# A change to a kernel

A Trainium2 kernel in raw Bass. Each change is traced through the code before it is run; then its result is given, and at the end why.

## The inputs

From the reference program:

~~~python
kernel_name = 'mk_xattn_ffn_d2_seqx_r4_3a98b7'
~~~

The reference program's inputs, by name, type and shape:

~~~text
x: float32 [4, 512, 512]
ctx_2048: float32 [4, 512, 512]
mask_BxS2_bk0: bool [4, 512]
L0_ffn_gate_w: float32 [1408, 512]
L0_ffn_up_w: float32 [1408, 512]
L0_ffn_down_w: float32 [512, 1408]
L0_ffn_gate_s: float32 [1408]
L0_ffn_up_s: float32 [1408]
L0_ffn_down_s: float32 [512]
L1_ffn_w_gate: float32 [2048, 512]
L1_ffn_w_up: float32 [2048, 512]
L1_ffn_w_down: float32 [512, 2048]
~~~

## The kernel

This version passes the check below. Parts that the changes do not touch are left out, as marked.

~~~python
import concourse.bass as bass
from concourse import mybir
from contextlib import ExitStack
T, D, B, S2 = 2048, 512, 4, 512
I0, I1 = 1408, 2048
P = 128
NT = T // P
TPB = NT // B
KD = D // P
C0, C1 = I0 // P, I1 // P
FP8_MAX, ACT_FLOOR, W_FLOOR = 448.0, 1e-4, 1e-6
Q_EPS, LN_EPS = 1e-5, 1e-5
ROUND_INT = 1.5 * 2.0 ** 23
ROUND_E4M3 = 1.5 * 2.0 ** 20
E4M3_LEAST = 2.0 ** -6
EXPONENT = 0x7F800000
MASKED = -1e30
ISQ_D, ISQ_I1 = float(D) ** -0.5, float(I1) ** -0.5
SM_SCALE = float(D) ** -0.5
def fused_blocks(nc, x, ctx_t, ctx_n, mask, gate_t, up_t, down_t, gate_s, up_s, down_s,
                 wg_t, wu_t, wd_t, had16, had128, eye, half, out):
    fp32, bf16, fp16 = mybir.dt.float32, mybir.dt.bfloat16, mybir.dt.float16
    i32, u8 = mybir.dt.int32, mybir.dt.uint8
    ALU = mybir.AluOpType
    ACT = mybir.ActivationFunctionType
    AX = mybir.AxisListType
    RMAX, RADD = bass.bass_isa.ReduceOp.max, bass.bass_isa.ReduceOp.add
    with ExitStack() as ctx:
        def sb(name, shape, dt=fp32):
            return ctx.enter_context(nc.sbuf_tensor(name, shape, dt))
        def sem(name):
            return ctx.enter_context(nc.semaphore(name))
        X = sb("X", [P, NT, D])
        H16 = sb("H16", [P, P], fp16)
        H128 = sb("H128", [P, P])
        I32 = sb("I32", [P, P])
        I16 = sb("I16", [P, P], bf16)
        mhalf = sb("mhalf", [P, 1])
# ... lines 39 to 62 left out
        KB = 256
        arena = sb("arena", [P, 161 * KB])
        def cut(kb, words, dt=fp32):
            a = arena[:, int(kb * KB):int(kb * KB) + words]
            return a if dt == fp32 else a.bitcast(dt)
        gW = cut(0, 2816, fp16).rearrange("p (k i) -> p k i", k=KD)
        uW = cut(11, 2816, fp16).rearrange("p (k i) -> p k i", k=KD)
# ... lines 70 to 79 left out
        a_q = [cut(120 + 2 * u, 512) for u in range(2)]
        a_xdq = [cut(124 + 2 * u, 512) for u in range(2)]
        a_xT = [cut(128 + 2 * u, 512).rearrange("p (k m) -> p k m", k=KD) for u in range(2)]
        w1a = [cut(132 + 6 * u, 1536).rearrange("p (w m) -> p w m", w=3) for u in range(2)]
# ... lines 84 to 102 left out
        HA = [cut(82 + 8 * u, 2048) for u in range(2)]
        HB = cut(98, 2048)
        HC = [cut(106 + 8 * u, 2048) for u in range(2)]
        hT = cut(122, 2048).rearrange("p (c m) -> p c m", c=C1)
        Y = cut(130, 2048)
# ... lines 108 to 123 left out
        ps = ctx.enter_context(nc.psum_tensor("ps", [P, 8, 512], fp32))
        def bank(i):
            return ps[:, i, :]
        def bank4(i):
            return ps[:, i, :].rearrange("p (k m) -> p k m", k=4)
        x_in = [sem(f"x_in{e}") for e in range(B)]
        cT_in, const_in, row_in, had_in = [sem(f"cT_in{e}") for e in range(B)], sem("const_in"), sem("row_in"), sem("had_in")
# ... lines 131 to 139 left out
        for g in "abcd":
            st_step[g], st_rstd[g] = sem(g + "_stat"), sem(g + "_rstd")
        a_xn_r, a_smalls, a_v_r, a_round, a_q_r, a_xdq_r, a_tp, a_xT_r, a_mm, a_add = (
            sem("a_" + n) for n in ("xn_ready", "smalls", "v_ready", "rounding", "q_ready", "xdq_ready", "transposed", "xT_ready", "product", "added"))
        b_xn_r, b_tp, b_xh_r, b_xl_r, b_gu, b_sil_r, b_h_r, b_hh_r, b_hl_r, b_dn, b_scaled, b_add = (
# ... lines 145 to 157 left out
        def tile_of(t, j):
            return t[:, bass.ds(j, 1), :].rearrange("p a d -> p (a d)")
        def wait(eng, s, v):
            if not isinstance(v, int) or v > 0:
                eng.wait_ge(s, v)
        def tiles(eng, body, lead, lag, start=None, peel=0):
            first = max(lag + 2 + lag % 2, peel)
            end = NT - max(lead, 1)
            end -= end % 2
            for k in range(-lead if start is None else start, first):
                body(k, k % 2)
            with eng.Fori(first // 2, end // 2) as pair:
                for u in range(2):
                    body(2 * pair + u, u)
            for k in range(end, NT + lag):
                body(k, k % 2)
        def blocks(t, e):
            return t[:, e, :, :].rearrange("p k (n m) -> p (k n) m", m=P)
        def flat(t, e):
            return t[:, e, :, :].rearrange("p k m -> p (k m)")
        def spread(t, e):
            return t[:, e, :].unsqueeze(2).to_broadcast([P, 16, P])
        def on(j):
            return not isinstance(j, int) or 0 <= j < NT
        block = ctx.enter_context(nc.Block())
        w1_src = [w.rearrange("(k p) i -> p k i", p=P) for w in (wg_t, wu_t)] + [wd_t.rearrange("(c p) n -> p c n", p=P)]
        def w1_chunk(n):
            if n < 8:
                return w1_src[n // 4][:, n % 4, :]
            return w1_src[2][:, 4 * (n - 8):4 * (n - 8) + 4, :]
        @block.sync
        def _(sp):
# ... lines 190 to 194 left out
            def w1a_load(k):
                if k >= 2:
                    sp.wait_ge(w1a_done, 3 * (k - 1))
                for i in range(2):
                    sp.dma_start(w1a[k % 2][:, i, :], w1_src[i][:, k // 4, D * (k % 4):D * (k % 4) + D]).then_inc(w1a_in[k % 2], 16)
                sp.dma_start(w1a[k % 2][:, 2, :], w1_src[2][:, k, :]).then_inc(w1a_in[k % 2], 16)
            for k in range(NT):
                w1a_load(k)
            sp.wait_ge(a_add, NT)
            sp.wait_ge(bc_sb, 1)
            sp.wait_ge(w1a_done, 3 * NT)
            for n in range(12):
                if n >= 2:
                    sp.wait_ge(w1_done, n - 1)
                sp.dma_start(w1raw[n % 2], w1_chunk(n)).then_inc(w1_in[n % 2], 16)
                if n == 0:
                    sp.dma_start(mrow.bitcast(i32), mask).then_inc(mask_in, 16)
            sp.wait_ge(w1_done, 12)
            for e in range(B):
                if e == 1:
                    sp.wait_ge(b_add, NT)
                if e:
                    sp.wait_ge(ctx2_in, 32 * e)
                for t, src in enumerate((ctx_t, ctx_n)):
                    sp.dma_start(ctxs[:, B - 1 - e, t, :, :], src[e].rearrange("(k p) m -> p k m", p=P)).then_inc(ctx2_in, 16)
            for j in range(0, NT, TPB):
                sp.wait_ge(d_add, j + TPB)
                sp.dma_start(out_v[:, j:j + TPB, :], X[:, j:j + TPB, :]).then_inc(out_done, 16)
            sp.wait_ge(out_done, 16 * B)
        @block.gpsimd
        def _(pool):
            def root(g, j, u):
                pool.wait_ge(st_step[g], 4 * j + 4)
                nc.gpsimd.tensor_tensor(rstd[:, u, :], ve[:, u, :], mhalf[:, :], ALU.pow).then_inc(st_rstd[g], 1)
            def maxima(e):
                pool.wait_ge(c_amax, e + 1)
                nc.gpsimd.partition_all_reduce(cmxa[:, e, :], cmx[:, e, :], P, RMAX).then_inc(c_all, 1)
            def context_rounding(e, step):
                if step == 0:
                    pool.wait_ge(c_step, 6 * e + 6)
                else:
                    pool.wait_ge(c_round, 2 * e + 1)
                nc.gpsimd.tensor_tensor(flat(wdq, e), flat(wdq, e), flat(ctxT, e), (ALU.add, ALU.subtract)[step]).then_inc(c_round, 1)
            pool.wait_ge(const_in, 32)
            maxima(0)
            for k in range(-2, NT):
                if 0 <= k < B - 1:
                    maxima(k + 1)
                if k + 2 < NT:
                    root("a", k + 2, k % 2)
                if k >= 0:
                    pool.wait_ge(a_round, 3 * k + 3)
                    wait(pool, a_xdq_r, 4 * k - 4)
                    nc.gpsimd.tensor_tensor(a_q[k % 2], a_t[k % 2], a_grid[k % 2], ALU.subtract).then_inc(a_q_r, 1)
                if k == 1:
                    for dst, src in ((gW, gate_t.rearrange("(k p) i -> p k i", p=P)), (uW, up_t.rearrange("(k p) i -> p k i", p=P)),
                                     (dW, down_t.rearrange("(c p) n -> p c n", p=P))):
                        pool.dma_start(dst, src).then_inc(w0_in, 16)
                if -1 <= k < 2 * B - 1:
                    context_rounding((k + 1) // 2, (k + 1) % 2)
            for j in range(TPB):
                root("b", j, j % 2)
            pool.wait_ge(prep, 1)
            nc.gpsimd.partition_all_reduce(wtot[:, :], wsum[:, :], P, RADD).then_inc(prep, 1)
            with pool.Fori(TPB // 2, NT // 2) as pair:
                for u in range(2):
                    root("b", 2 * pair + u, u)
            tiles(pool, lambda k, u: on(k) and root("c", k, u), 0, 0)
            def butterfly(j, u, s):
                src, dst = (HA[u], HB, HA[u], HB)[s], (HB, HA[u], HB, HC[u])[s]
                if s == 0:
                    pool.wait_ge(d_h_r, 4 * j + 4)
                wait(pool, d_bf, 4 * j + s)
                wait(pool, d_bfs, 4 * j + s)
                if s == 3:
                    wait(pool, d_htp, 4 * j - 4)
                a, b = (t.rearrange("p (a t w) -> p a t w", t=2, w=P << s) for t in (src, dst))
                nc.gpsimd.tensor_tensor(b[:, :, 1, :], a[:, :, 0, :], a[:, :, 1, :], ALU.subtract).then_inc(d_bfs, 1)
            def narrow_butterfly(j, u):
                pool.wait_ge(d_xn_r, j + 1)
                wait(pool, d_tp, j - 1)
                for s, (src, dst) in enumerate(((d_xn[u], d_xm), (d_xm, d_xb[u]))):
                    wait(pool, d_xb_r, 4 * j + 2 * s)
                    a, b = (t.rearrange("p (a t w) -> p a t w", t=2, w=P << s) for t in (src, dst))
                    nc.gpsimd.tensor_tensor(b[:, :, 0, :], a[:, :, 0, :], a[:, :, 1, :], ALU.add).then_inc(d_xb_r, 1)
                    nc.gpsimd.tensor_tensor(b[:, :, 1, :], a[:, :, 0, :], a[:, :, 1, :], ALU.subtract).then_inc(d_xb_r, 1)
            def d_body(k, u):
                if on(k - 1):
                    butterfly(k - 1, 1 - u, 0)
                if on(k + 2):
                    root("d", k + 2, u)
                if on(k - 1):
                    for s in range(1, 4):
                        butterfly(k - 1, 1 - u, s)
                if on(k + 2):
                    narrow_butterfly(k + 2, u)
            tiles(pool, d_body, 2, 1)
        def bf_bank(i):
            return ps[:, i, :].bitcast(bf16).rearrange("p (c m) -> p c m", c=8)
        qT_bank = ps[:, 4, 0:256].bitcast(bf16).rearrange("p (k m) -> p k m", k=KD)
        def used(c, n):
            return n - 1 if c >= 2 else (n, n - 2)[c]
        @block.scalar
        def _(act):
            for dst, src in ((I32[:, :], eye), (mhalf[:, :], half)):
                act.dma_start(dst, src).then_inc(const_in, 16)
            for dst, src in ((gs[:, :], gate_s), (us[:, :], up_s), (ds_row[:, :], down_s)):
                act.dma_start(dst, src).then_inc(row_in, 16)
            def context_scaled(e):
                act.wait_ge(c_step, 6 * e + 4)
                for b in range(16):
                    nc.scalar.activation(flat(wdq, e)[:, b * P:b * P + P], flat(ctxT, e)[:, b * P:b * P + P], ACT.Copy,
                                         scale=cinv[:, e, b:b + 1]).then_inc(c_scaled, 1)
            def context_back(e):
                act.wait_ge(c_round, 2 * e + 2)
                for b in range(16):
                    nc.scalar.activation(flat(wdq, e)[:, b * P:b * P + P], flat(wdq, e)[:, b * P:b * P + P], ACT.Copy,
                                         scale=csd[:, e, b:b + 1]).then_inc(wdq_r, 1)
            def b_evac(g, t):
                act.wait_ge(b_tp, 4 * g + t + 1)
                if t == 0:
                    wait(act, b_gu, C0 * g)
                nc.scalar.activation(xhT[:, :, t * P:t * P + P], bank4(4 + t % 2), ACT.Copy).then_inc(b_xh_r, 1)
            def a_body(k, u):
                if on(k + 1):
                    w = 1 - u
                    act.wait_ge(a_smalls, 5 * (k + 1) + 5)
                    wait(act, a_round, 3 * k)
                    for b in range(KD):
                        nc.scalar.activation(a_v[w][:, b * P:b * P + P], a_xn[w][:, b * P:b * P + P], ACT.Copy,
                                             scale=a_sm[:, w, 3, b:b + 1]).then_inc(a_v_r, 1)
                if on(k):
                    act.wait_ge(a_q_r, k + 1)
                    wait(act, a_tp, k - 1)
                    for b in range(KD):
                        nc.scalar.activation(a_xdq[u][:, b * P:b * P + P], a_q[u][:, b * P:b * P + P], ACT.Copy,
                                             scale=a_sm[:, u, 4, b:b + 1]).then_inc(a_xdq_r, 1)
                    if isinstance(k, int) and 1 <= k < B:
                        context_scaled(k)
                    if isinstance(k, int) and k % 2 == 1 and 3 <= k < 2 * B:
                        context_back(k // 2)
                    act.wait_ge(a_tp, k + 1)
                    wait(act, a_mm, k - 1)
                    nc.scalar.activation(a_xT[u], bank4(u), ACT.Copy).then_inc(a_xT_r, 1)
                    if isinstance(k, int) and k == 0:
                        context_back(0)
                    if isinstance(k, int) and k == NT - 1:
                        b_evac(0, 0)
                        b_evac(0, 1)
                    act.wait_ge(w1a_in[u], 48 * (k // 2) + 48 if isinstance(k, int) else 24 * (k - u) + 48)
                    for i in range(3):
                        nc.scalar.activation(w1a[u][:, i, :], w1a[u][:, i, :], ACT.Abs,
                                             accum_out=wabs[:, i, bass.ds(k, 1)]).then_inc(w1a_done, 1)
            context_scaled(0)
            tiles(act, a_body, 1, 0, peel=2 * B)
            def b_high(g, c):
                act.wait_ge(b_h_r, C0 * g + c + 1)
                if c == 0:
                    wait(act, b_dn, 4 * g)
                nc.scalar.activation(hh[:, c, :], b_h[c % 2], ACT.Copy).then_inc(b_hh_r, 1)
            def b_group(g, last):
                for c in range(C0):
                    n = C0 * g + c
                    act.wait_ge(b_gu, n + 1)
                    wait(act, b_h_r, used(c, n))
                    nc.scalar.activation(b_sil[c % 2], bank(2 * (c % 2)), ACT.Silu, scale=gs[:, c:c + 1]).then_inc(b_sil_r, 1)
                    if c >= 1:
                        b_high(g, c - 1)
                b_high(g, C0 - 1)
                if not last:
                    for t in range(4):
                        b_evac(g + 1, t)
            b_evac(0, 2)
            b_evac(0, 3)
            act.wait_ge(row_in, 48)
            b_group(0, False)
            with act.Fori(1, 3) as g:
                b_group(g, False)
            b_group(3, True)
            def d_high(j):
                act.wait_ge(d_tp, j + 1)
                wait(act, d_f, j)
                nc.scalar.activation(d_xh, bank4(4), ACT.Copy).then_inc(d_xh_r, 1)
            def d_round(j, u):
                act.wait_ge(d_fsm, 6 * j + 6)
                wait(act, d_q_r, j)
                nc.scalar.activation(d_r, bank(5), ACT.Copy, bias=ROUND_INT, scale=f_sm[:, u, 3:4]).then_inc(d_fr, 1)
            def d_quantized(j, u):
                act.wait_ge(d_qtp, j + 1)
                wait(act, d_gu, 4 * j - 4)
                nc.scalar.activation(d_qT[u], qT_bank, ACT.Copy).then_inc(d_qT_r, 1)
            def c_body(k, u):
                w = 1 - u
                if on(k + 1):
                    act.wait_ge(c_tp, k + 2)
                    wait(act, c_sc, k)
                    nc.scalar.activation(c_xT[w], bank4(4 + w), ACT.Copy).then_inc(c_xT_r, 1)
                if on(k - 1):
                    act.wait_ge(c_ptp, k)
                    wait(act, c_ro, k - 2)
                    nc.scalar.activation(c_pT[w], bank4(w), ACT.Copy).then_inc(c_pT_r, 1)
                if on(k):
                    act.wait_ge(c_neg, 2 * k + 2)
                    wait(act, c_ptp, k - 1)
                    wait(act, c_norm, 2 * k - 2)
                    nc.scalar.activation(c_p[u], bank(2 + u), ACT.Exp, bias=c_sm[:, u, 1:2], scale=SM_SCALE,
                                         accum_out=c_sm[:, u, 2:3]).then_inc(c_p_r, 1)
                if isinstance(k, int) and k == NT - 1:
                    d_high(0)
            tiles(act, c_body, 1, 1)
            def d_silu(k, u, n):
                i = 4 * k + n
                act.wait_ge(d_gu, i + 1)
                wait(act, d_h_r, i - 1)
                nc.scalar.activation(d_sil[n % 2], bank(2 * (n % 2)), ACT.Silu, scale=f_sm[:, u, 4:5]).then_inc(d_sil_r, 1)
            def d_body(k, u):
                w = 1 - u
                front, mid, back, out_part = on(k + 1), on(k), on(k - 2), on(k - 3)
                if mid:
                    d_silu(k, u, 0)
# ... lines 415 to 424 left out
                if back:
                    for n in range(4):
                        act.wait_ge(d_htp, 4 * (k - 2) + n + 1)
                        if n == 0:
                            wait(act, d_y, 4 * (k - 2))
                        nc.scalar.activation(hT[:, 4 * n:4 * n + 4, :], bank4(6 + n % 2), ACT.Copy).then_inc(d_hT_r, 1)
                if mid:
                    d_silu(k, u, 2)
# ... lines 433 to 452 left out
            d_quantized(0, 0)
            tiles(act, d_body, 1, 3, start=0)
        @block.vector
        def _(dve):
            V = nc.vector
            def stats(g, j, u):
                s = st_step[g]
                wait(dve, s, 4 * j - 4)
                wait(dve, st_rstd[g], j - 1)
                V.bn_stats(bn[:, u, :], tile_of(X, j)).then_inc(s, 1)
                dve.wait_ge(s, 4 * j + 1)
                V.memset(carrier[:, u:u + 1], 0.0).then_inc(s, 1)
                V.bn_aggr(mv[:, u, :], bn[:, u, :]).then_inc(s, 1)
                dve.wait_ge(s, 4 * j + 3)
                V.tensor_scalar(ve[:, u, :], mv[:, u, 1:2], LN_EPS, None, ALU.add).then_inc(s, 1)
            def norm(g, j, u, dst, ready):
                dve.wait_ge(st_rstd[g], j + 1)
                V.tensor_scalar(dst, tile_of(X, j), mv[:, u, 0:1], rstd[:, u, :], ALU.subtract, ALU.mult).then_inc(ready, 1)
            dve.wait_ge(const_in, 32)
            V.tensor_copy(I16[:, :], I32[:, :]).then_inc(eye16, 1)
            def context_amax(e):
                dve.wait_ge(cT_in[e], 16)
                V.tensor_reduce(cmx[:, e, :], blocks(ctxT, e), AX.X, ALU.max, apply_absolute_value=True).then_inc(c_amax, 1)
            def context_scales(e):
                n = 6 * e
                dve.wait_ge(c_all, e + 1)
                V.tensor_scalar(csafe[:, e, :], cmxa[:, e, :], W_FLOOR, None, ALU.max).then_inc(c_step, 1)
                dve.wait_ge(c_step, n + 1)
                V.reciprocal(cinv[:, e, :], csafe[:, e, :]).then_inc(c_step, 1)
                V.tensor_scalar(csd[:, e, :], csafe[:, e, :], 1.0 / FP8_MAX, None, ALU.mult).then_inc(c_step, 1)
                dve.wait_ge(c_step, n + 3)
                V.tensor_scalar(cinv[:, e, :], cinv[:, e, :], FP8_MAX, None, ALU.mult).then_inc(c_step, 1)
            def context_grid(e):
                dve.wait_ge(c_scaled, 16 * e + 16)
                grid = flat(ctxT, e)
                V.tensor_scalar(grid.bitcast(i32), flat(wdq, e).bitcast(i32), EXPONENT, None, ALU.bitwise_and).then_inc(c_step, 1)
                dve.wait_ge(c_step, 6 * e + 5)
                V.tensor_scalar(grid, grid, E4M3_LEAST, ROUND_E4M3, ALU.max, ALU.mult).then_inc(c_step, 1)
            def a_scales(j, u):
                n = 5 * j
                a, safe, inv, to8, back = (a_sm[:, u, i, :] for i in range(5))
                dve.wait_ge(a_xn_r, j + 1)
                V.tensor_reduce(a, a_xn[u].rearrange("p (b m) -> p b m", m=P), AX.X, ALU.max,
                                apply_absolute_value=True).then_inc(a_smalls, 1)
                dve.wait_ge(a_smalls, n + 1)
                V.tensor_scalar(safe, a, ACT_FLOOR, None, ALU.max).then_inc(a_smalls, 1)
                dve.wait_ge(a_smalls, n + 2)
                V.reciprocal(inv, safe).then_inc(a_smalls, 1)
                V.tensor_scalar(back, safe, 1.0 / FP8_MAX, None, ALU.mult).then_inc(a_smalls, 1)
                dve.wait_ge(a_smalls, n + 4)
                V.tensor_scalar(to8, inv, FP8_MAX, None, ALU.mult).then_inc(a_smalls, 1)
            def a_rounding(j, u):
                n = 3 * j
                dve.wait_ge(a_v_r, 4 * j + 4)
                wait(dve, a_round, n)
                V.tensor_scalar(a_pow.bitcast(i32), a_v[u].bitcast(i32), EXPONENT, None, ALU.bitwise_and).then_inc(a_round, 1)
                dve.wait_ge(a_round, n + 1)
                wait(dve, a_q_r, j - 1)
                V.tensor_scalar(a_grid[u], a_pow, E4M3_LEAST, ROUND_E4M3, ALU.max, ALU.mult).then_inc(a_round, 1)
                dve.wait_ge(a_round, n + 2)
                V.tensor_tensor(a_t[u], a_v[u], a_grid[u], ALU.add).then_inc(a_round, 1)
            def mask_rows():
                dve.wait_ge(mask_in, 16)
                V.tensor_reduce(vrow[:, :], mrow[:, :].rearrange("p (e m) -> p e m", e=B), AX.X, ALU.max).then_inc(prep0, 1)
                V.tensor_scalar(mbias[:, :], mrow[:, :], 1.0, -MASKED, ALU.subtract, ALU.mult).then_inc(prep0, 1)
            def b_stats(g, t):
                stats("b", 4 * g + t, t % 2)
            def b_norm(g, t):
                wait(dve, b_tp, 4 * g + t - 3)
                norm("b", 4 * g + t, t % 2, b_xn[t], b_xn_r)
            def b_low(g, t):
                j = 4 * g + t
                dve.wait_ge(b_xh_r, j + 1)
                V.tensor_tensor(xlT[:, :, t * P:t * P + P], bank4(4 + t % 2), xhT[:, :, t * P:t * P + P],
                                ALU.subtract).then_inc(b_xl_r, 1)
            def a_body(k, u):
                w = 1 - u
                number = isinstance(k, int)
                if number and k == 3:
                    dve.wait_ge(bc_ps, 1)
                    V.tensor_copy(ds_bc[:, :], bank(7)).then_inc(bc_sb, 1)
                if number and 0 <= k < B - 1:
                    context_amax(k + 1)
                if number and 1 <= k < B:
                    context_scales(k)
                if number and 1 < k <= B:
                    dve.wait_ge(x_in[k - 1], 16)
                if on(k + 2):
                    stats("a", k + 2, u)
                if number and k == -2:
                    context_scales(0)
                if on(k):
                    a_rounding(k, u)
                if on(k + 1):
                    wait(dve, a_v_r, 4 * k)
                    wait(dve, a_xdq_r, 4 * k)
                    norm("a", k + 1, w, a_xn[w], a_xn_r)
                    a_scales(k + 1, w)
                if on(k - 2):
                    dve.wait_ge(a_mm, k - 1)
                    V.tensor_tensor(tile_of(X, k - 2), tile_of(X, k - 2), bank(2 + u), ALU.add).then_inc(a_add, 1)
                if number and k == NT:
                    b_low(0, 0)
                    b_low(0, 1)
                if number and -1 <= k < B and k:
                    context_grid(max(k, 0))
                if number and k == NT - 1:
                    b_stats(0, 0)
                    for t in range(4):
                        if t < 3:
                            b_stats(0, t + 1)
                        b_norm(0, t)
            V.memset(one_f[:, :], 1.0).then_inc(prep0, 1)
            V.memset(one_bf[:, :], 1.0).then_inc(prep0, 1)
            context_amax(0)
            dve.wait_ge(x_in[0], 16)
            tiles(dve, a_body, 2, 2)
            b_low(0, 2)
            b_low(0, 3)
            dve.wait_ge(w1a_done, 3 * NT)
            V.tensor_reduce(wsum[:, :], wabs[:, :, :], AX.X, ALU.add).then_inc(prep, 1)
            dve.wait_ge(prep, 2)
            V.tensor_scalar(wscale[:, :], wtot[:, :], 1.0 / (D * I1), Q_EPS, ALU.mult, ALU.max).then_inc(prep, 1)
            dve.wait_ge(prep, 3)
            V.tensor_scalar(thr[:, :], wscale[:, :], 0.5, None, ALU.mult).then_inc(prep, 1)
            V.tensor_scalar(nthr[:, :], wscale[:, :], -0.5, None, ALU.mult).then_inc(prep, 1)
            def h_low(g, c):
                dve.wait_ge(b_hh_r, C0 * g + c + 1)
                if c == 0:
                    wait(dve, b_dn, 4 * g)
                V.tensor_tensor(hl[:, c, :], b_h[c % 2], hh[:, c, :], ALU.subtract).then_inc(b_hl_r, 1)
            def round_weights(n, u, i):
                dve.wait_ge(w1_in[u], (n - u) * 8 + 16)
                wait(dve, w1_done, n - 1)
                V.tensor_scalar(b_mark[u], w1raw[u], nthr[:, bass.ds(i, 1)], None, ALU.is_lt).then_inc(w1_mark, 1)
                dve.wait_ge(w1_mark, n + 1)
                V.scalar_tensor_tensor(W1[:, bass.ds(n, 1), :].rearrange("p a w -> p (a w)"), w1raw[u], thr[:, bass.ds(i, 1)],
                                       b_mark[u], ALU.is_gt, ALU.subtract).then_inc(w1_done, 1)
            def d_norm(j, u):
                wait(dve, d_xb_r, 4 * j - 4)
                norm("d", j, u, d_xn[u], d_xn_r)
            def d_low(j):
                dve.wait_ge(d_xh_r, j + 1)
                V.tensor_tensor(d_xl, bank4(4), d_xh, ALU.subtract).then_inc(d_xl_r, 1)
            def d_quantize(j):
                dve.wait_ge(d_fr, j + 1)
                wait(dve, d_qtp, j)
                V.tensor_scalar(d_q, d_r, ROUND_INT, None, ALU.subtract).then_inc(d_q_r, 1)
            def front_scales(j, u):
                n = 6 * j
                c = [f_sm[:, u, i:i + 1] for i in range(6)]
                dve.wait_ge(d_f, j + 1)
                wait(dve, d_h_r, 4 * j - 4)
                wait(dve, d_fr, j - 1)
                V.tensor_reduce(c[0], bank(5), AX.X, ALU.max, apply_absolute_value=True).then_inc(d_fsm, 1)
                dve.wait_ge(d_fsm, n + 1)
                V.tensor_scalar(c[1], c[0], ISQ_D, Q_EPS, ALU.mult, ALU.max).then_inc(d_fsm, 1)
                dve.wait_ge(d_fsm, n + 2)
                V.reciprocal(c[2], c[1]).then_inc(d_fsm, 1)
                V.tensor_scalar(c[4], c[1], 1.0 / 127.0, wscale[:, 0:1], ALU.mult, ALU.mult).then_inc(d_fsm, 1)
                V.tensor_scalar(c[5], c[1], 1.0 / 127.0, wscale[:, 1:2], ALU.mult, ALU.mult).then_inc(d_fsm, 1)
                dve.wait_ge(d_fsm, n + 3)
                V.tensor_scalar(c[3], c[2], 127.0 * ISQ_D, None, ALU.mult).then_inc(d_fsm, 1)
            def c_body(k, u):
                w = 1 - u
                if on(k + 2):
                    stats("c", k + 2, u)
                if on(k - 1):
                    dve.wait_ge(c_p_r, k)
                    wait(dve, c_add, k - 2)
                    V.reciprocal(c_sm[:, w, 3:4], c_sm[:, w, 2:3]).then_inc(c_norm, 1)
                    e = (k - 1) // 4
                    dve.wait_ge(c_norm, 2 * k - 1)
                    V.tensor_tensor(c_sm[:, w, 4:5], c_sm[:, w, 3:4], valid[:, bass.ds(e, 1)], ALU.mult).then_inc(c_norm, 1)
                if on(k + 2):
                    wait(dve, c_tp, k + 1)
                    norm("c", k + 2, u, c_xn[u], c_xn_r)
                if on(k):
                    dve.wait_ge(c_sc, k + 1)
                    wait(dve, c_p_r, k - 1)
                    V.tensor_reduce(c_sm[:, u, 0:1], bank(2 + u), AX.X, ALU.max, negate=True).then_inc(c_neg, 1)
                    dve.wait_ge(c_neg, 2 * k + 1)
                    V.tensor_scalar(c_sm[:, u, 1:2], c_sm[:, u, 0:1], SM_SCALE, None, ALU.mult).then_inc(c_neg, 1)
                if isinstance(k, int) and k == NT - 1:
                    d_low(0)
                if isinstance(k, int) and k == NT:
                    d_quantize(0)
                if on(k - 1):
                    dve.wait_ge(c_norm, 2 * k)
                    dve.wait_ge(c_ro, k)
                    V.scalar_tensor_tensor(tile_of(X, k - 1), bank(6 + w), c_sm[:, w, 4:5], tile_of(X, k - 1),
                                           ALU.mult, ALU.add).then_inc(c_add, 1)
                if isinstance(k, int) and k == NT - 2:
                    stats("d", 0, 0)
                    stats("d", 1, 1)
                    d_norm(0, 0)
                    d_norm(1, 1)
                if isinstance(k, int) and k == NT - 1:
                    front_scales(0, 0)
            def b_group(g, last):
                for c in range(C0):
# ... lines 654 to 658 left out
                    if c >= 1:
                        h_low(g, c - 1)
                    if not last:
                        if c in (1, 3, 5, 7):
                            b_stats(g + 1, c // 2)
                        if c in (2, 4, 6, 8):
                            b_norm(g + 1, c // 2 - 1)
                            round_weights(4 * g + c // 2 - 1, (c // 2 - 1) % 2, g)
                    if c == 9 and isinstance(g, int) and g == 0:
                        mask_rows()
                h_low(g, C0 - 1)
                if not last:
                    b_low(g + 1, 0)
                    b_low(g + 1, 1)
                for t in range(4):
                    if t in (1, 2) and not last:
                        b_low(g + 1, t + 1)
                    j = 4 * g + t
# ... lines 677 to 691 left out
            b_group(3, True)
            tiles(dve, c_body, 2, 1, start=0)
            def d_hidden(k, u, n):
                i = 4 * k + n
                dve.wait_ge(d_sil_r, i + 1)
                if n == 0:
                    wait(dve, d_bf, 4 * k - 4)
                    wait(dve, d_bfs, 4 * k - 4)
                V.scalar_tensor_tensor(HA[u][:, D * n:D * n + D], bank(2 * (n % 2) + 1), f_sm[:, u, 5:6], d_sil[n % 2],
                                       ALU.mult, ALU.mult).then_inc(d_h_r, 1)
            def butterfly(j, u, s):
                src, dst = (HA[u], HB, HA[u], HB)[s], (HB, HA[u], HB, HC[u])[s]
                if s == 0:
                    dve.wait_ge(d_h_r, 4 * j + 4)
                wait(dve, d_bf, 4 * j + s)
                wait(dve, d_bfs, 4 * j + s)
                if s == 3:
                    wait(dve, d_htp, 4 * j - 4)
                a, b = (t.rearrange("p (a t w) -> p a t w", t=2, w=P << s) for t in (src, dst))
                V.tensor_tensor(b[:, :, 0, :], a[:, :, 0, :], a[:, :, 1, :], ALU.add).then_inc(d_bf, 1)
            def back_scales(j, u):
# ... lines 713 to 715 left out
                for i in range(4):
                    dve.wait_ge(d_Y_r, 4 * j + i + 1)
                    V.tensor_reduce(c[i], Y[:, D * i:D * i + D], AX.X, ALU.max, apply_absolute_value=True).then_inc(d_ysm, 1)
                dve.wait_ge(d_ysm, n + 4)
                V.tensor_reduce(c[4], y_sm[:, u, 0:4], AX.X, ALU.max).then_inc(d_ysm, 1)
                dve.wait_ge(d_ysm, n + 5)
                V.tensor_scalar(c[5], c[4], ISQ_I1, Q_EPS, ALU.mult, ALU.max).then_inc(d_ysm, 1)
                dve.wait_ge(d_ysm, n + 6)
                V.reciprocal(c[6], c[5]).then_inc(d_ysm, 1)
# ... lines 725 to 727 left out
            def d_body(k, u):
                w = 1 - u
                front, mid, bfly, back, out_part = on(k + 1), on(k), on(k - 1), on(k - 2), on(k - 3)
                early = isinstance(k, int) and 0 <= k < 3
                if out_part:
                    j = k - 3
                    for i in range(2):
                        part = slice(1024 * i, 1024 * i + 1024)
                        dve.wait_ge(d_yr, 2 * j + i + 1)
                        wait(dve, d_yqtp, 2 * j)
                        V.tensor_scalar(yq[:, part], yr[:, part], ROUND_INT, None, ALU.subtract).then_inc(d_yq_r, 1)
                if mid:
                    d_hidden(k, u, 0)
                if early:
                    d_hidden(k, u, 1)
                    d_low(k + 1)
                    front_scales(k + 1, w)
                if bfly:
                    butterfly(k - 1, w, 0)
                if on(k + 2):
                    stats("d", k + 2, u)
                if mid and not early:
                    d_hidden(k, u, 1)
                if bfly:
                    butterfly(k - 1, w, 1)
                if on(k + 2):
                    d_norm(k + 2, u)
                if out_part:
                    dve.wait_ge(d_dn, j + 1)
                    V.scalar_tensor_tensor(tile_of(X, j), bank(5), y_sm[:, w, 8:9], tile_of(X, j),
                                           ALU.mult, ALU.add).then_inc(d_add, 1)
                if front and not early:
                    d_low(k + 1)
                    front_scales(k + 1, w)
                if mid:
                    d_hidden(k, u, 2)
                if bfly:
                    butterfly(k - 1, w, 2)
                if front:
                    d_quantize(k + 1)
                if back:
                    back_scales(k - 2, u)
                if mid:
                    d_hidden(k, u, 3)
                if bfly:
                    butterfly(k - 1, w, 3)
            tiles(dve, d_body, 2, 3, start=0)
        @block.tensor
        def _(pe):
            M = nc.tensor.matmul
            def transposes(dst, src, eye_sb, done):
                for b in range(KD):
                    last = nc.tensor.transpose(dst[:, b, :], src[:, b * P:b * P + P], eye_sb)
                last.then_inc(done, 1)
            def b_transpose(g, t):
                j = 4 * g + t
                pe.wait_ge(b_xn_r, j + 1)
                wait(pe, b_xl_r, j - 1)
                transposes(bank4(4 + t % 2), b_xn[t], I32[:, :], b_tp)
            def a_body(k, u):
                pe.wait_ge(a_xdq_r, 4 * k + 4)
                wait(pe, a_xT_r, k - 1)
                transposes(bank4(u), a_xdq[u], I32[:, :], a_tp)
                if isinstance(k, int) and k == NT - 1:
                    b_transpose(0, 0)
                    b_transpose(0, 1)
                pe.wait_ge(a_xT_r, k + 1)
                wait(pe, a_add, k - 1)
                pe.wait_ge(wdq_r, 16 * (k // 4) + 16)
                for b in range(KD):
                    last = M(bank(2 + u), a_xT[u][:, b, :],
                             wdq[:, bass.ds(k // 4, 1), b, :].rearrange("p a m -> p (a m)"), start=(b == 0), stop=(b == KD - 1))
                last.then_inc(a_mm, 1)
                if isinstance(k, int) and k == 0:
                    pe.wait_ge(prep0, 2)
                    pe.wait_ge(row_in, 48)
                    M(bank(7), one_f[:, :], ds_row[:, :], start=True, stop=True).then_inc(bc_ps, 1)
            pe.wait_ge(const_in, 32)
            tiles(pe, a_body, 0, 0)
            def d_transpose(j, u):
                pe.wait_ge(d_xb_r, 4 * j + 4)
                wait(pe, d_qT_r, j)
                transposes(bank4(4), d_xb[u], I32[:, :], d_tp)
            def d_transform(j):
                pe.wait_ge(had_in, 32)
                pe.wait_ge(d_xl_r, j + 1)
                wait(pe, d_add, j - 3)
                for b in range(KD):
                    for part in (d_xh, d_xl):
                        last = M(bank(5)[:, b * P:b * P + P], part[:, b, :], H16[:, :],
                                 start=(part is d_xh), stop=(part is d_xl))
                last.then_inc(d_f, 1)
            def d_quantized(j):
                pe.wait_ge(d_q_r, j + 1)
                transposes(qT_bank, d_q, I16[:, :], d_qtp)
            def c_body(k, u):
                w = 1 - u
                if on(k + 1):
                    pe.wait_ge(c_xn_r, k + 2)
                    wait(pe, c_xT_r, k)
                    transposes(bank4(4 + w), c_xn[w], I32[:, :], c_tp)
                if isinstance(k, int) and k == 1:
                    pe.wait_ge(bc_sb, 2)
                    pe.wait_ge(b_scaled, NT)
                if on(k - 1):
                    pe.wait_ge(c_p_r, k)
                    wait(pe, c_pT_r, k - 2)
                    transposes(bank4(w), c_p[w], I32[:, :], c_ptp)
                if on(k):
                    e = k // 4
                    pe.wait_ge(ctx2_in, 32 * e + 32)
                    pe.wait_ge(c_xT_r, k + 1)
                    wait(pe, c_p_r, k - 1)
                    M(bank(2 + u), one_bf[:, :], mbias[:, bass.ds(S2 * e, S2)], start=True, stop=False)
                    for b in range(KD):
                        last = M(bank(2 + u), c_xT[u][:, b, :],
                                 ctxs[:, bass.ds(B - 1 - e, 1), 0, b, :].rearrange("p a m -> p (a m)"), start=False, stop=(b == KD - 1))
                    last.then_inc(c_sc, 1)
                if isinstance(k, int) and k == NT - 1:
                    pe.wait_ge(c_xT_r, NT)
                    d_transpose(0, 0)
                if on(k - 1):
                    e = (k - 1) // 4
                    pe.wait_ge(c_pT_r, k)
                    wait(pe, c_add, k - 2)
                    for b in range(KD):
                        last = M(bank(6 + w), c_pT[w][:, b, :],
                                 ctxs[:, bass.ds(B - 1 - e, 1), 1, b, :].rearrange("p a m -> p (a m)"), start=(b == 0), stop=(b == KD - 1))
                    last.then_inc(c_ro, 1)
                if isinstance(k, int) and k == NT - 1:
                    d_transform(0)
            def b_group(g, last_group):
                pe.wait_ge(b_xl_r, 4 * g + 4)
                for c in range(C0):
                    wait(pe, b_h_r, used(c, C0 * g + c))
# ... lines 863 to 867 left out
                    last.then_inc(b_gu, 1)
                if not last_group:
                    b_transpose(g + 1, 0)
                    b_transpose(g + 1, 1)
                for t in range(4):
                    if t in (1, 2) and not last_group:
                        b_transpose(g + 1, t + 1)
                    wait(pe, b_scaled, 4 * g + t - 1)
# ... lines 876 to 896 left out
            b_group(3, True)
            tiles(pe, c_body, 1, 1, start=0)
            def gate_up(k, u, n):
                if n == 0:
                    pe.wait_ge(d_qT_r, k + 1)
                wait(pe, d_h_r, 4 * k + n - 1)
                for i, W in enumerate((Wg, Wu)):
                    for b in range(KD):
                        last = M(bank(2 * (n % 2) + i), d_qT[u][:, b, :], W[:, b, D * n:D * n + D],
                                 start=(b == 0), stop=(b == KD - 1))
                last.then_inc(d_gu, 1)
            def d_body(k, u):
                w = 1 - u
                front, mid, back, out_part = on(k + 1), on(k), on(k - 2), on(k - 3)
                if mid:
                    gate_up(k, u, 0)
# ... lines 913 to 922 left out
                if out_part:
# ... lines 924 to 927 left out
                    last.then_inc(d_dn, 1)
                if isinstance(k, int) and k == 2:
                    pe.wait_ge(c_add, NT)
                if back:
# ... lines 932 to 935 left out
                    for n in range(4):
                        if n >= 2:
                            pe.wait_ge(d_hT_r, 4 * j + n - 1)
                        transposes(bank4(6 + n % 2), HC[u][:, D * n:D * n + D], I32[:, :], d_htp)
                if front:
                    d_transform(k + 1)
# ... lines 942 to 956 left out
            d_quantized(0)
            tiles(pe, d_body, 1, 3, start=0)
def kernel(x, ctx_2048, mask_BxS2_bk0, L0_ffn_gate_w, L0_ffn_up_w, L0_ffn_down_w, L0_ffn_gate_s, L0_ffn_up_s,
           L0_ffn_down_s, L1_ffn_w_gate, L1_ffn_w_up, L1_ffn_w_down):
# ... lines 961 to 986 left out
    args = [nc.dram_tensor(f"in_{n}", a.shape, mybir.dt.from_np(a.dtype), kind="ExternalInput").ap() for n, a in arrays.items()]
    out = nc.dram_tensor("out_x", (T, D), mybir.dt.float32, kind="ExternalOutput").ap()
    fused_blocks(nc, *args, out)
    r = run_bass_kernel_spmd(nc, [{f"in_{n}": a for n, a in arrays.items()}], core_ids=[0])
    return r.results[0]["out_x"].reshape(B, S2, D)
~~~

## The check

Each version is built for the chip and then run in the instruction-level simulator with its race detector on. The run must end, and the outputs must be finite and agree with the reference within bounds. A version can fail by a data race, a semaphore race, a deadlock, NaN or inf, wrong values, a read of memory that it has not written, or a refusal by the build. The simulator fills memory that was never written with NaN and refuses most reads of bytes that still belong to an earlier tile.

## Change 1, to the kernel above

~~~diff
--- before.py
+++ after.py
@@ -250,8 +250,10 @@
                     for dst, src in ((gW, gate_t.rearrange("(k p) i -> p k i", p=P)), (uW, up_t.rearrange("(k p) i -> p k i", p=P)),
                                      (dW, down_t.rearrange("(c p) n -> p c n", p=P))):
                         pool.dma_start(dst, src).then_inc(w0_in, 16)
-                if -1 <= k < 2 * B - 1:
-                    context_rounding((k + 1) // 2, (k + 1) % 2)
+                if k in (-1, 0):
+                    context_rounding(0, k + 1)
+                elif 2 <= k < 2 * B:
+                    context_rounding(k // 2, k % 2)
             for j in range(TPB):
                 root("b", j, j % 2)
             pool.wait_ge(prep, 1)
@@ -331,13 +333,11 @@
                                              scale=a_sm[:, u, 4, b:b + 1]).then_inc(a_xdq_r, 1)
                     if isinstance(k, int) and 1 <= k < B:
                         context_scaled(k)
-                    if isinstance(k, int) and k % 2 == 1 and 3 <= k < 2 * B:
-                        context_back(k // 2)
                     act.wait_ge(a_tp, k + 1)
                     wait(act, a_mm, k - 1)
                     nc.scalar.activation(a_xT[u], bank4(u), ACT.Copy).then_inc(a_xT_r, 1)
-                    if isinstance(k, int) and k == 0:
-                        context_back(0)
+                    if isinstance(k, int) and k in BACK:
+                        context_back(BACK.index(k))
                     if isinstance(k, int) and k == NT - 1:
                         b_evac(0, 0)
                         b_evac(0, 1)
@@ -345,8 +345,9 @@
                     for i in range(3):
                         nc.scalar.activation(w1a[u][:, i, :], w1a[u][:, i, :], ACT.Abs,
                                              accum_out=wabs[:, i, bass.ds(k, 1)]).then_inc(w1a_done, 1)
+            BACK = (0, 3, 6, 8)
             context_scaled(0)
-            tiles(act, a_body, 1, 0, peel=2 * B)
+            tiles(act, a_body, 1, 0, peel=2 * B + 2)
             def b_high(g, c):
                 act.wait_ge(b_h_r, C0 * g + c + 1)
                 if c == 0:
@@ -554,8 +555,8 @@
                 if number and k == NT:
                     b_low(0, 0)
                     b_low(0, 1)
-                if number and -1 <= k < B and k:
-                    context_grid(max(k, 0))
+                if number and (k == -1 or 2 <= k <= B):
+                    context_grid(max(k - 1, 0))
                 if number and k == NT - 1:
                     b_stats(0, 0)
                     for t in range(4):
@@ -566,7 +567,7 @@
             V.memset(one_bf[:, :], 1.0).then_inc(prep0, 1)
             context_amax(0)
             dve.wait_ge(x_in[0], 16)
-            tiles(dve, a_body, 2, 2)
+            tiles(dve, a_body, 2, 2, peel=B + 2)
             b_low(0, 2)
             b_low(0, 3)
             dve.wait_ge(w1a_done, 3 * NT)
@@ -785,9 +786,12 @@
                 wait(pe, b_xl_r, j - 1)
                 transposes(bank4(4 + t % 2), b_xn[t], I32[:, :], b_tp)
             def a_body(k, u):
-                pe.wait_ge(a_xdq_r, 4 * k + 4)
-                wait(pe, a_xT_r, k - 1)
-                transposes(bank4(u), a_xdq[u], I32[:, :], a_tp)
+                if on(k + 1):
+                    pe.wait_ge(a_xdq_r, 4 * k + 8)
+                    wait(pe, a_xT_r, k)
+                    transposes(bank4(1 - u), a_xdq[1 - u], I32[:, :], a_tp)
+                if not on(k):
+                    return
                 if isinstance(k, int) and k == NT - 1:
                     b_transpose(0, 0)
                     b_transpose(0, 1)
@@ -803,7 +807,7 @@
                     pe.wait_ge(row_in, 48)
                     M(bank(7), one_f[:, :], ds_row[:, :], start=True, stop=True).then_inc(bc_ps, 1)
             pe.wait_ge(const_in, 32)
-            tiles(pe, a_body, 0, 0)
+            tiles(pe, a_body, 1, 0)
             def d_transpose(j, u):
                 pe.wait_ge(d_xb_r, 4 * j + 4)
                 wait(pe, d_qT_r, j)
~~~

### Trace

1. Hunks in order.
- Pool: `context_rounding` goes from `-1 <= k < 2 * B - 1` to k in (-1, 0) for e=0 and k = 2..7 for e = k//2. It touches wdq, ctxT, c_step and c_round.
- ACT: `context_back` moves after the `a_xT` copy, keyed by `BACK = (0, 3, 6, 8)`, and the peel goes from 8 to 10. It touches wdq, c_round and wdq_r.
- DVE: `context_grid` goes from e=0 at k=-1 and e=k at k=1..3, to e=0 at k=-1 and e=k-1 at k=2..4. The peel is now 6. It touches ctxT, wdq, c_scaled and c_step.
- PE: the transposes run one tile ahead in `bank4(1 - u)`, with lead 1. It touches banks 0 and 1, a_xdq, a_xdq_r, a_xT_r and a_tp.

2. Pool hunk. k=-1 gives (0,0), k=0 gives (0,1), k=1 gives nothing, k=2 and 3 give (1,0) and (1,1), k=4 and 5 give e=2, k=6 and 7 give e=3. All eight calls are present, once each, in order. Step 0 waits `c_step, 6 * e + 6`; step 1 waits `c_round, 2 * e + 1`. For e=1 that is c_step 12. Does that value come from the same DVE event as before? It depends on DVE's order of increments, taken up in step 5.

3. ACT hunk. In `tiles`, first = max(2, 10) = 10 and end = 15 rounded down to 14, so k = -1..9 are integers, the Fori covers 5..6 (k = 10..13), then 14 and 15 follow. BACK's largest entry, 8, is an integer trip. `BACK` is bound before `tiles` calls `a_body`, so the name exists at use. `context_back(e)` waits `c_round, 2 * e + 2`: e=1 at ACT k=3 needs Pool k=3, and e=2 at ACT k=6 needs Pool k=5. For e=3 at ACT k=8, Pool k=7 is needed. Pool trip k waits a_round 3k+3 from DVE's trip k, which needs a_v(k) from ACT's trip k-1, so nothing runs backwards here. Matmuls need wdq_r 32 at k=4, 48 at k=8 and 64 at k=12, all later than ACT 3, 6 and 8.

4. PE hunk. k=-1 has u=1, so `bank4(1 - u)` is bank 0 with `a_xdq[0]` and the wait a_xdq_r 4. Trip 0 waits a_xdq_r 8 and fills bank 1, then a_xT_r 1, then matmul 0. Trip 1 waits a_xT_r 1 and refills bank 0, whose tile 0 has been copied out. A middle trip, k=6, waits a_xdq_r 32 and a_xT_r 6, so tile 5 has left bank 1 before tile 7 goes in. At k=15 `on(16)` is false and the matmul runs; at k=-1 the `return` skips it. Ranges: first=2, end=14, so -1..1, 2..13 and 14..15.
Can the lead make a cycle? Matmul k now sits behind xdq(k+1). ACT's xdq(k+1) needs a_tp k, a_q_r k+2 and the earlier part of ACT's trip k+1. ACT's xT(k) waits a_mm k-1, that is matmul k-2, which precedes it in PE order. DVE's `a_mm, k - 1` in trip k comes after a_rounding(k) and norm(k+1), and it needs matmul k-2, hence xdq(k-1). No cycle arises from this hunk.

5. DVE hunk. first = max(4, 6) = 6, so k = -2..5 are integers and k=4 reaches `context_grid(3)`. k=4 also now executes `dve.wait_ge(x_in[k - 1], 16)` for x_in[3]; the matching load is in left-out SP lines and is not judged.
Next comes c_step, incremented only in `context_scales` (four times) and `context_grid` (twice) among the printed lines. The left-out DVE lines lie in b_group, back_scales and later phases, which follow this loop on DVE's own stream.
Trip values:
- k=-2: `context_scales(0)`, waits 1 and 3, total 4.
- k=-1: `context_grid(0)`, wait 5, total 6.
- k=0: neither call, total 6.
- k=1: `context_scales(1)`, n=6. After the first op the total is 7 and the wait is 7; two more give 9 and the wait is 9; the last gives 10. No grid in this trip, total 10.
- k=2: the order inside `a_body` matters. `if number and 1 <= k < B: context_scales(k)` stands near the top, and `context_grid(max(k - 1, 0))` near the bottom.

6. Is `context_scales(2)` at k=2 satisfiable? n = 6 * 2 = 12. It first waits `c_all, 3`, which Pool's `maxima(2)` at Pool k=1 supplies from c_amax 3, given in DVE's trip 1. Then `V.tensor_scalar(csafe...)` raises c_step to 11. Then `dve.wait_ge(c_step, n + 1)` asks for 13. The missing two increments are those of `context_grid(1)`, which lies further down the same DVE trip, behind this wait. The other engines only wait on c_step: `act.wait_ge(c_step, 6 * e + 4)` and `pool.wait_ge(c_step, 6 * e + 6)`. So DVE stops with c_step at 11, permanently. In the earlier version grid(1) ran at the end of trip 1, making 12 before scales(2), so 13 was reached by the first op.

7. Does anything stop or misbehave sooner? DVE's trip 1 needs a_v_r 8 from ACT's trip 0. ACT trip 0 needs a_q_r 1 (Pool k=0), a_tp 1 (PE k=-1), and for `context_back(0)` c_round 2, from Pool k=-1 and k=0; all are available. Norm(2) in DVE trip 1 needs a_xdq_r 4, also ACT trip 0. Pool k=1 needs root(3), from DVE's stats(3) in trip 1, but `maxima(2)` precedes even that in the Pool trip. DVE therefore gets to trip 2 on every schedule.
As for early memory conflicts: `context_scaled(1)` on ACT waits c_step 10, complete after scales(1), and reads ctxT block 1, which DVE rewrites only in grid(1). The value 11 satisfies no foreign wait meant for another event. Bank 0 and 1 writes are ordered as in step 4.

8. What follows the stall: Pool stops at k=2 because it needs a_round 9 from DVE's trip 2, and would also need c_step 12. ACT lacks a_smalls for later tiles, PE lacks xdq, and SP waits on w1a_done. Every engine ends blocked.

9. Weighing. The PE lead, the ACT schedule and the Pool schedule close on their waits. The DVE reordering leaves the absolute c_step thresholds (n = 6e) unmet: scales(2) waits for 13 with 11 counted, and the two increments sit behind it on the same queue. This is certain on every schedule and is met before any finding in later phases. The forecast is a hang at DVE trip 2.

Verdict before the run: it deadlocks (chance of passing: 2 in 100).

### Result

The version deadlocked.

~~~text
DeadlockException: Deadlock detected!
simulate(): machine quiescent with 9 timeline(s) still parked — deadlock:
  Core 0: DVE waits for an instruction of its own.
  The program has branches, so an instruction said to be still to come may never run.
  Core 0: DVE is stuck at I-2077 (Reciprocal, kernel.py:482): c_step (Sem129) is 11 and must be >= 13. DVE I-2077 (Reciprocal, kernel.py:482) would add 1, but DVE is stuck at it; 12 more instructions would add to it.
  Core 0: PE is stuck at I-4243 (EventSemaphore, just before kernel.py:781): a_xdq_ready (Sem144) is 8 and must be >= 12. ACT I-688 (Activation, kernel.py:332) would add 1, but comes 6 instructions after I-681, where ACT is stuck; 47 more instructions would add to it.
  Core 0: PL is stuck at I-203 (TensorTensor, kernel.py:228): a_stat (Sem131) is 16 and must be >= 20. DVE I-2084 (BNStats, kernel.py:463) would add 1, but comes 4 instructions after I-2077, where DVE is stuck; 23 more instructions would add to it.
  Core 0: ACT is stuck at I-681 (EventSemaphore, just before kernel.py:326): a_smalls (Sem140) is 15 and must be >= 20. DVE I-2103 (TensorReduce, kernel.py:496) would add 1, but comes 15 instructions after I-2077, where DVE is stuck; 34 more instructions would add to it.
  Core 0: SP is stuck at I-77 (DMACopy, kernel.py:199): w1a_done (Sem116) is 6 and must be >= 9. ACT I-713 (Activat
~~~

## Trying a fix

Step 6 found it: DVE's Reciprocal needs c_step 13 and has 11, because `context_grid(1)` sits behind `context_scales(2)`. The other stuck engines trail DVE. A repair must restore grid-before-scales order; trip 3's `context_grid(2)` and `context_scales(3)` have the same slip, and one moved call mends both.

~~~diff
--- before.py
+++ after.py
@@ -535,4 +535,6 @@
                 if number and 0 <= k < B - 1:
                     context_amax(k + 1)
+                if number and (k == -1 or 2 <= k <= B):
+                    context_grid(max(k - 1, 0))
                 if number and 1 <= k < B:
                     context_scales(k)
@@ -556,6 +558,4 @@
                     b_low(0, 0)
                     b_low(0, 1)
-                if number and (k == -1 or 2 <= k <= B):
-                    context_grid(max(k - 1, 0))
                 if number and k == NT - 1:
                     b_stats(0, 0)
~~~

c_step reaches 12 and 16 in trip 2, 18 and 22 in trip 3, and 24 in trip 4, matching every 6e threshold. The new risk is the earlier wait for c_scaled 32, 48 and 64; ACT trips 1 to 3 supply them from DVE work of the trips before. The added wait on x_in[3] rests on a left-out load that is likely present, so a pass is probable. Chance of passing: 88 in 100.

The patched version passed the check.

The run confirms that the moved call cures the fault and that the changed Pool, ACT and PE schedules end with right values in the simulator; the patched version was not run on a chip. The wait for x_in[3], a guess at left-out lines, is met. Given up is slack: grid(1) to grid(3) keep their trips 2 to 4, but DVE now waits for `c_scaled` near the top, ahead of `stats` and `a_rounding`. No hunk was run alone. The word "must" above is too strict: `context_scales(2)` uses nothing that `context_grid(1)` makes, so renumbering every `c_step` threshold for the new order is another possible repair; it was not run.

## Why change 1 failed

The deciding rule is in the code's own arithmetic: `n = 6 * e` assumes that both increments of every earlier `context_grid` come ahead of `context_scales(e)` on DVE's queue. Before the change, grid(0) ran in trip -1 and grid(1) to grid(3) late in trips 1 to 3, so each came ahead of the next scales call. The Trainium skill's PSUM page calls the VectorE queue strict FIFO, so a chip would hang too; not run there.

The trace in hindsight. The forecast of a hang at DVE trip 2 was right, and steps 5 and 6 decided it. One statement in step 8 is false: "Pool stops at k=2 because it needs a_round 9". The message has Pool held at a_stat 16, needing 20, which is `root("a", k + 2, k % 2)` with k + 2 = 4; that call precedes the a_round wait in the same trip. The first run did not test the PE lead or the ACT order past that trip. The patched version keeps both and passes, which bears out the closing of the waits in steps 3 and 4 together with the other hunks. Step 5 left the x_in[3] load open, and the pass shows that this wait is met.

To carry over. When a change delays one of several calls that share a semaphore with absolute thresholds, recount that semaphore trip by trip in the incrementing engine's own order, since an increment moved behind the engine's own wait on that semaphore can never arrive if the wait's count cannot be reached without it.
